# A change to a kernel

A Trainium2 kernel in raw Bass. Each change is traced through the code before it is run; then its result is given, and at the end why.

## The inputs

The reference program's inputs, by name, type and shape:

~~~text
x: float32 [8, 256, 512]
ctx_2048: float32 [8, 256, 512]
mask_1x1xSxS2_fc1: float32 [1, 1, 256, 256]
mask_Bx1xSxS2_ff1: float32 [8, 1, 256, 256]
L0_xattn_w_q: float32 [512, 512]
L0_xattn_w_k: float32 [512, 512]
L0_xattn_w_v: float32 [512, 512]
L0_xattn_w_o: float32 [512, 512]
L0_xattn_alpha: float32 []
L1_xattn_Wqkv0: float32 [3072, 256]
L1_xattn_Wqkv1: float32 [3072, 256]
L1_xattn_Winj0: float32 [3072, 256]
L1_xattn_Winj1: float32 [3072, 256]
L1_xattn_Wo: float32 [256, 1024]
L1_xattn_bo: float32 [256]
L1_xattn_r_w_bias: float32 [16, 64]
L2_xattn_ln1_s: float32 [512]
L2_xattn_ln1_b: float32 [512]
L2_xattn_w_qkv: float32 [512, 1536]
L2_xattn_b_qkv: float32 [1536]
L2_xattn_w_ao: float32 [512, 512]
L2_xattn_b_ao: float32 [512]
L2_xattn_ln2_s: float32 [512]
L2_xattn_ln2_b: float32 [512]
L2_xattn_w_q: float32 [512, 512]
L2_xattn_b_q: float32 [512]
L2_xattn_w_kv: float32 [512, 1024]
L2_xattn_b_kv: float32 [1024]
L2_xattn_w_co: float32 [512, 512]
L2_xattn_b_co: float32 [512]
L2_xattn_ln3_s: float32 [512]
L2_xattn_ln3_b: float32 [512]
L2_xattn_w1: float32 [512, 2048]
L2_xattn_b1: float32 [2048]
L2_xattn_w2: float32 [2048, 512]
L2_xattn_b2: float32 [512]
L3_xattn_ln1_w: float32 [512]
L3_xattn_ln1_b: float32 [512]
L3_xattn_ln2_w: float32 [512]
L3_xattn_ln2_b: float32 [512]
L3_xattn_maa_x: float32 [512]
L3_xattn_maa_w1: float32 [512, 160]
L3_xattn_maa_w2: float32 [5, 32, 512]
L3_xattn_maa_stack: float32 [1, 5, 512]
L3_xattn_time_decay: float32 [512]
L3_xattn_td_w1: float32 [512, 64]
L3_xattn_td_w2: float32 [64, 512]
L3_xattn_u: float32 [32, 16, 1]
L3_xattn_Wr: float32 [512, 512]
L3_xattn_Wk: float32 [512, 512]
L3_xattn_Wv: float32 [512, 512]
L3_xattn_Wg: float32 [512, 512]
L3_xattn_Wo: float32 [512, 512]
L3_xattn_gn_w: float32 [512]
L3_xattn_gn_b: float32 [512]
L3_xattn_ffn_maa_k: float32 [512]
L3_xattn_ffn_maa_r: float32 [512]
L3_xattn_Wfk: float32 [512, 512]
L3_xattn_Wfr: float32 [512, 512]
L3_xattn_Wfv: float32 [512, 512]
~~~

## The kernel

This version passes the check below. Parts that the changes do not touch are left out, as marked.

~~~python
from contextlib import ExitStack
import concourse.bass as bass
from concourse import mybir
P = 128
ALU = mybir.AluOpType
ACT = mybir.ActivationFunctionType
AXIS = mybir.AxisListType
F32 = mybir.dt.float32
F32R = mybir.dt.float32r
BATCH, TOK, FEAT = 8, 256, 512
TT, FT = TOK // P, FEAT // P
class Semaphores:
# ... lines 13 to 24 left out
    for s, count in sems:
# ... lines 26 to 31 left out
def context_attention(nc, semaphores, x, xT, cT, w_q, w_k, w_v, w_oT, alpha, x1):
    PAIRS = BATCH // 2
    SCALE = float(FEAT) ** -0.5
    ALL = slice(None)
    with ExitStack() as ctx:
        def sb(name, shape, dtype=F32):
            return ctx.enter_context(nc.sbuf_tensor("l0_" + name, shape, dtype))
        def parts(name, shape):
            return [sb(f"{name}_{part}", shape, F32R) for part in ("hi", "lo")]
# ... lines 41 to 43 left out
        def sem(name, credit=0):
            s = semaphores.allocate("l0_" + name)
            if credit:
                loop_sems.append((s, credit))
            return s
        def slots(name, credit=1):
            return [sem(f"{name}{u}", credit) for u in range(2)]
        wq, wk, wv, wo = (sb(n, [P, FT, FEAT]) for n in ("wq", "wk", "wv", "wo"))
# ... lines 52 to 59 left out
        pr = [sb(f"pr{u}", [P, TT, TOK]) for u in range(2)]
# ... lines 61 to 68 left out
        ps_s = ps("ps_s", [P, TT, TOK])
        ps_t = ps("ps_t", [P, TT, TOK])
        ps_d = ps("ps_d", [P, TT, FEAT])
        ident_made, w_loaded, alpha_loaded = sem("ident_made"), sem("w_loaded"), sem("alpha_loaded")
        wv_loaded = sem("wv_loaded")
# ... lines 74 to 77 left out
        stored = slots("stored", 16)
# ... lines 79 to 214 left out
        def _(act):
# ... lines 216 to 219 left out
            with act.Fori(1, PAIRS + 1) as g:
                def round_inputs(u):
                    act.wait_ge(loaded[u], 32 * g + 32)
                    act.wait_ge(scored[u], g)
                    act.activation(xs[u][0][:, :, :], xt[u][:, :, :], ACT.Copy).then_inc(rounded[u], 1)
                    act.activation(cs[u][0][:, :, :], ct[u][:, :, :], ACT.Copy).then_inc(rounded[u], 1)
# ... lines 226 to 228 left out
                def exponentials(u):
# ... lines 230 to 232 left out
                    for m in range(TT):
                        ins = act.activation(pr[u][:, m, :], ps_s[:, m, :], ACT.Exp, bias=shift[u][:, m:m + 1],
                                             scale=SCALE, accum_out=mass[u][:, m:m + 1])
# ... lines 236 to 243 left out
        def _(dve):
            dve.wait_ge(alpha_loaded, 16)
            for k, (hi, lo) in enumerate((qk, vo)):
                for m in range(FT):
                    dve.wait_ge(w_hi_kept, FT * k + m + 1)
                    dve.tensor_tensor(lo[:, m, :], w_bank(m), hi[:, m, :].bitcast(F32), ALU.subtract).then_inc(w_kept, 1)
            with dve.Fori(1, PAIRS + 1) as g:
                def keep_values(u):
                    dve.wait_ge(cv_summed[u], g + 1)
                    dve.tensor_copy(cv[u][0][:, :, :], ps_cv[:, :, :]).then_inc(cv_hi_kept[u], 1)
                    dve.wait_ge(cv_hi_kept[u], g + 1)
                    dve.tensor_tensor(cv[u][1][:, :, :], ps_cv[:, :, :], cv[u][0][:, :, :].bitcast(F32),
                                      ALU.subtract).then_inc(cv_kept[u], 1)
                def keep_queries(u):
                    dve.wait_ge(y_hi_kept[u], g + 1)
                    dve.tensor_tensor(yt[u][1][:, :, :], ps_y[:, :, :], yt[u][0][:, :, :].bitcast(F32),
                                      ALU.subtract).then_inc(y_kept[u], 1)
                def row_max(u):
                    dve.wait_ge(scored[u], g + 1)
                    dve.wait_ge(probs_made[u], g)
                    dve.tensor_reduce(top[u][:, :], ps_s[:, :, :], AXIS.X, ALU.max, negate=True).then_inc(topped[u], 1)
                    dve.wait_ge(topped[u], g + 1)
                    dve.tensor_scalar(shift[u][:, :], top[u][:, :], SCALE, None, ALU.mult).then_inc(shifted[u], 1)
                def keep_turned(u):
# ... lines 268 to 271 left out
                    dve.tensor_tensor(prT[u][1][:, :, :], ps_t[:, :, :], prT[u][0][:, :, :].bitcast(F32),
                                      ALU.subtract).then_inc(turned_kept[u], 1)
                    dve.reciprocal(gain[u][:, :], mass[u][:, :]).then_inc(inverted[u], 1)
                    dve.wait_ge(inverted[u], g + 1)
                    dve.tensor_scalar(gain[u][:, :], gain[u][:, :], alpha_col[:, 0:1], None, ALU.mult).then_inc(gained[u], 1)
                def add(u):
# ... lines 278 to 280 left out
                    dve.wait_ge(stored[u], 16 * g)
                    for m in range(TT):
                        ins = dve.scalar_tensor_tensor(out=res[u][:, m, :], in0=ps_d[:, m, :], scalar=gain[u][:, m:m + 1],
                                                       in1=xn[u][:, m, :], op0=ALU.mult, op1=ALU.add)
                    ins.then_inc(added[u], 1)
                keep_queries(0)
                keep_values(0)
                keep_queries(1)
                row_max(0)
                keep_values(1)
                keep_turned(0)
                row_max(1)
# ... lines 293 to 305 stand in the diff
        def ps(name, shape):
            return ctx.enter_context(nc.psum_tensor("l1_" + name, shape, F32))
        loop_sems = []
        def sem(name, per_unit=0):
            s = semaphores.allocate("l1_" + name)
# ... lines 311 to 319 stand in the diff
        ident, mean_of = sb("ident", [P, P]), sb("mean_of", [P, P])
        zu = [sb(f"zu{u}", [P, SLOTS, FEAT]) for u in range(2)]
        x_hi, x_lo = ([sb(f"x_{n}{u}", [P, SLOTS, FEAT], F32R) for u in range(2)] for n in ("hi", "lo"))
# ... lines 323 to 325 left out
        pr = [sb(f"pr{t}", [P, 2, FEAT]) for t in range(QT)]
        pT = [sb(f"pT{h}", [P, QT, FEAT]) for h in range(2)]
        top, mass, inv = (sb(n, [P, QT, 2]) for n in ("top", "mass", "inv"))
        o_hi, o_lo = ([sb(f"o_{n}{u}", [P, FEAT], F32R) for u in range(2)] for n in ("hi", "lo"))
        acc = sb("acc", [P, BATCH, CT, FEAT])
        ps_s = ps("ps_s", [P, 2, 2, FEAT])
# ... lines 332 to 339 stand in the diff
        q_summed, q_kept, k_summed, k_kept, v_summed, v_kept = (
            sem(n, 1) for n in ("q_summed", "q_kept", "k_summed", "k_kept", "v_summed", "v_kept"))
        scored, exped, turned = sem("scored", 2 * QT), sem("exped", 2 * QT), sem("turned", 2 * QT)
        topped, inverted, scaled = sem("topped", QT), sem("inverted", QT), sem("scaled", QT)
# ... lines 344 to 351 stand in the diff
        def zu_there(g, b):
            return at(g, BATCH // 2, b // 2, 32)
        def own(h):
            return slice(h * DH, (h + 1) * DH)
        def each_pass(eng, unit):
            with eng.Fori(1, PAIRS) as g:
                for b in range(BATCH):
                    unit(g, b, lambda d: True)
            for b in range(BATCH):
                unit(PAIRS, b, lambda d: b + d < BATCH)
        def batch_rows(a, b):
            return a[b, :, :].rearrange("(t p) n -> p t n", p=P)
        def pair_of(a, g):
            return a[g, :, :] if isinstance(g, int) else a[bass.ds(g, 1), :, :].rearrange("o p n -> p (o n)")
# ... lines 366 to 375 stand in the diff
                sp.dma_start(qb[:, :], pair_of(q_bias, g)).then_inc(qb_loaded, 16)
            def load_zu(b):
# ... lines 378 to 391 stand in the diff
            for b in range(BATCH):
                sp.dma_start(acc[:, b, :, :], batch_rows(z, b)).then_inc(acc_loaded, 16)
            def unit(g, b, there):
                if there(3):
# ... lines 396 to 414 stand in the diff
        def _(pe):
            pe.wait_ge(ident_made, 2)
            def project(part, bank, b):
                for half in range(2):
                    here = slice(half * TOK, (half + 1) * TOK)
                    for s in range(SLOTS):
                        for w, x in ((w_lo, x_hi), (w_hi, x_lo), (w_hi, x_hi)):
                            mm = pe.matmul(bank[:, here], w[:, part, half * SLOTS + s, :], x[b % 2][:, s, here],
                                           start=(s == 0 and w is w_lo), stop=(s == SLOTS - 1 and w is w_hi and x is x_hi),
                                           skip_group_check=True)
                return mm
# ... lines 426 to 446 stand in the diff
                    pe.wait_ge(q_kept, of(g, b, 1, 0))
                    pe.wait_ge(k_kept, of(g, b, 1, 0))
                pe.wait_ge(exped, of(g, b, 2 * QT, 2 * (t - 2) + 1))
                for h in range(2):
                    pe.matmul(ps_s[:, t % 2, h, :], q[b % 2][own(h), t * P:(t + 1) * P], k[b % 2][own(h), :],
# ... lines 452 to 459 left out
            def mix(g, b, there):
# ... lines 461 to 463 left out
                pe.wait_ge(added, of(g, b - 1, CT, 0))
                if there(2):
                    pe.wait_ge(q_kept, of(g, b + 2, 1, 0))
                for t in range(QT):
                    for h in range(2):
                        mm = pe.matmul(ps_a[own(h), :], v[b % 2][:, t, own(h)], pT[h][:, t, :],
                                       start=(t == 0), stop=(t == QT - 1), skip_group_check=True)
                        if t == QT - 1:
                            mm.then_inc(mixed, 1)
            def contract_output(g, b, there):
# ... lines 474 to 476 left out
                for m, bank in enumerate((ps_a, ps_b)):
                    if m == 1:
                        pe.wait_ge(added, of(g, b - 1, CT, 1))
                        if there(2):
# ... lines 481 to 483 left out
                                       stop=(w is wo_hi and o is o_hi))
                    mm.then_inc(y_summed, 1)
            queries(1, 0)
# ... lines 487 to 495 stand in the diff
            score(1, 0, 3)
            turn(1, 0, 0)
            values(1, 1)
            turn(1, 0, 1)
            def unit(g, b, there):
                if there(1):
# ... lines 502 to 504 left out
                if there(2):
                    pe.wait_ge(added, of(g, b - 1, CT, 0))
                    queries(g, b + 2)
                turn(g, b, 3)
                if there(2):
                    pe.wait_ge(added, of(g, b - 1, CT, 1))
# ... lines 511 to 524 left out
            def means(b):
                pe.wait_ge(added, of(PAIRS, b, CT, 1))
                if b >= 2:
                    pe.wait_ge(centred, b - 1)
                for m in range(CT):
                    mm = pe.matmul(ps_s[:, b % 2, 0, :], mean_of[:, :], acc[:, b, m, :], start=(m == 0), stop=(m == CT - 1))
                mm.then_inc(means_summed, 1)
            def variances(b):
                pe.wait_ge(squared, b + 1)
# ... lines 534 to 540 stand in the diff
                    means(b)
                if b >= 1:
                    variances(b - 1)
# ... lines 544 to 550 stand in the diff
                act.wait_ge(y_summed, of(g, -1, CT, 1))
# ... lines 552 to 558 stand in the diff
                    act.wait_ge(qb_loaded, 16 * g + 16 if b else 16)
                act.wait_ge(q_summed, of(g, b, 1, 0))
                act.activation(q[b % 2][:, :], ps_a[:, :], ACT.Identity, bias=qb[:, 0:1]).then_inc(q_kept, 1)
            def keep_keys(g, b):
                act.wait_ge(k_summed, of(g, b, 1, 0))
                act.activation(k[b % 2][:, :], ps_b[:, :], ACT.Copy, scale=SCALE).then_inc(k_kept, 1)
            def exponentials(g, b, t):
                act.wait_ge(topped, of(g, b, QT, t))
                act.wait_ge(turned, of(g, b - 1, 2 * QT, 2 * t + 1))
                for h in range(2):
                    act.activation(pr[t][:, h, :], ps_s[:, t % 2, h, :], ACT.Exp, bias=top[:, t, h:h + 1],
                                   accum_out=mass[:, t, h:h + 1]).then_inc(exped, 1)
            def keep_turned(g, b, t):
                act.wait_ge(turned, of(g, b, 2 * QT, 2 * t))
                act.activation(pT[0][:, :, t * P:(t + 1) * P], ps_t[0][:, :, :], ACT.Copy).then_inc(turned_kept[0], 1)
            def round_output(g, b):
# ... lines 575 to 586 stand in the diff
            keep_keys(1, 1)
            exponentials(1, 0, 2)
            keep_turned(1, 0, 0)
            exponentials(1, 0, 3)
            keep_turned(1, 0, 1)
            round_inputs(1, 2)
# ... lines 593 to 598 stand in the diff
                if there(2):
                    keep_queries(g, b + 2)
                keep_turned(g, b, 3)
                if there(2):
# ... lines 603 to 605 left out
                if there(3):
                    round_inputs(g, b + 3)
                round_output(g, b)
                if b == 5 and there(BATCH):
                    round_w(0, g + 1)
                if there(1):
                    exponentials(g, b + 1, 2)
                    keep_turned(g, b + 1, 0)
                    exponentials(g, b + 1, 3)
                    keep_turned(g, b + 1, 1)
                if b == 5 and there(BATCH):
# ... lines 617 to 640 stand in the diff
            pool.memset(eps[:, :], 1e-5).then_inc(eps_made, 1)
            def split_inputs(g, b):
                pool.wait_ge(x_rounded, of(g, b, 1, 0))
                pool.tensor_tensor(x_lo[b % 2][:, :, :], zu[b % 2][:, :, :], x_hi[b % 2][:, :, :].bitcast(F32),
                                   ALU.subtract).then_inc(x_split, 1)
            def scale(g, b, t):
# ... lines 647 to 653 stand in the diff
            split_inputs(1, 2)
            def unit(g, b, there):
                if there(1):
                    scale(g, b + 1, 0)
                    scale(g, b + 1, 1)
                if there(3):
                    split_inputs(g, b + 3)
                if there(1):
# ... lines 662 to 676 stand in the diff
                dve.wait_ge(wo_rounded, 1 * g)
                dve.tensor_tensor(wo_lo[:, :], wo_raw[:, :], wo_hi[:, :].bitcast(F32), ALU.subtract).then_inc(wo_split, 1)
            def tops(g, b, t):
                dve.wait_ge(scored, of(g, b, 2 * QT, 2 * t + 1))
                dve.tensor_reduce(top[:, t, :], ps_s[:, t % 2, :, :], AXIS.X, ALU.max, negate=True).then_inc(topped, 1)
# ... lines 682 to 684 left out
            def keep_turned(g, b, t):
                dve.wait_ge(turned, of(g, b, 2 * QT, 2 * t + 1))
                dve.tensor_copy(pT[1][:, :, t * P:(t + 1) * P], ps_t[1][:, :, :]).then_inc(turned_kept[1], 1)
            def keep_values(g, b):
                dve.wait_ge(v_summed, of(g, b, 1, 0))
                dve.tensor_copy(v[b % 2][:, :, :].rearrange("p t d -> p (t d)"), ps_b[:, :]).then_inc(v_kept, 1)
            def split_output(g, b):
                dve.wait_ge(o_rounded, of(g, b, 1, 0))
                dve.tensor_tensor(o_lo[b % 2][:, :], ps_a[:, :], o_hi[b % 2][:, :].bitcast(F32), ALU.subtract).then_inc(o_split, 1)
            def add(g, b):
                dve.wait_ge(acc_loaded, 16 * BATCH)
                for m, bank in enumerate((ps_a, ps_b)):
                    dve.wait_ge(y_summed, of(g, b, CT, m))
                    dve.wait_ge(added, of(g, b - BATCH, CT, m))
                    if isinstance(g, int):
                        ins = dve.scalar_tensor_tensor(out=acc[:, b, m, :], in0=bank[:, :], scalar=bo_col[:, m:m + 1],
                                                       in1=acc[:, b, m, :], op0=ALU.add, op1=ALU.add)
# ... lines 702 to 714 stand in the diff
            inverse(1, 0, 2)
            inverse(1, 0, 3)
            keep_values(1, 1)
            keep_turned(1, 0, 1)
            dve.wait_ge(bo_loaded, 16)
            def unit(g, b, there):
# ... lines 721 to 726 stand in the diff
                    inverse(g, b + 1, 1)
                keep_turned(g, b, 3)
                if b == 0:
                    split_wo(g)
                split_output(g, b)
                if there(1):
# ... lines 733 to 745 left out
                if b == 5 and there(BATCH):
                    split_w(1, g + 1)
            each_pass(dve, unit)
            for b in range(BATCH):
                dve.wait_ge(means_summed, b + 1)
                dve.wait_ge(added, of(PAIRS, b, CT, 1))
# ... lines 752 to 757 stand in the diff
class Near:
    def __init__(self, b, count):
        self.prev, self.cur, self.next, self.after = (i // BATCH if 0 <= i < count else None for i in (b - 1, b, b + 1, b + 2))
def token_attentions(nc, semaphores, layers):
    HEADS, DH = 16, 32
    GROUP = P // DH
    GROUPS = HEADS // GROUP
    STEPS = 2 * GROUPS
    RING = 4
# ... lines 767 to 769 left out
    SCALE = DH ** -0.5
    UNITS = ("Q0", "Q1", "K0", "K1", "V0", "V1")
    NU = len(UNITS)
    with ExitStack() as ctx:
        def sb(name, shape, dtype=F32):
            return ctx.enter_context(nc.sbuf_tensor(f"tok_{name}", shape, dtype))
# ... lines 776 to 778 left out
        def sem(name, per_batch=0):
            s = semaphores.allocate(f"tok_{name}")
            if per_batch:
                loop_sems.append((s, 2 * per_batch))
            return s
        ws = {n: sb("ws" + n, [P, FT, FEAT]) for n in "QK"}
        ws["V"], ws["O"] = ws["Q"], ws["K"]
        w_hi, w_lo = ({n: sb(f"w_{part}{n}", [P, FT, FEAT], F32R) for n in "QKVO"} for part in ("hi", "lo"))
# ... lines 787 to 797 left out
        rstd, offset = sb("rstd", [P, TT]), sb("offset", [P, TT])
# ... lines 799 to 804 left out
        pr = [sb(f"pr{i}", [P, 2, TT, TOK]) for i in range(RING)]
        pT = [sb(f"pT{i}", [P, 2, TT, TOK]) for i in range(2)]
# ... lines 807 to 811 left out
        cx_hi, cx_lo = ([sb(f"cx_{part}{u}", [P, FT, TOK], F32R) for u in range(2)] for part in ("hi", "lo"))
        ps_s = ps("ps_s", [P, GROUP, TT, TOK])
# ... lines 814 to 817 left out
        w_loaded, w_rounded, w_split = ({n: sem(f"w_{what}_{n}") for n in "QKVO"} for what in ("loaded", "rounded", "split"))
        x_loaded, mask_loaded = ([sem(f"{n}_loaded{u}") for u in range(2)] for n in ("x", "mask"))
        c_loaded, c_rounded, c_split = (sem("c_" + n) for n in ("loaded", "rounded", "split"))
        ln_turned, ln_rounded, ln_full, ln_split = sem("ln_turned", 1), sem("ln_rounded", 2), sem("ln_full", 2), sem("ln_split", 1)
        stored = sem("stored", 16)
# ... lines 823 to 827 left out
        scored, inverted, mixed, share_kept, mixed_kept, ctx_rounded, ctx_split = (
# ... lines 829 to 860 left out
        def _(sp):
# ... lines 862 to 875 left out
            def load_mask(g, b, i):
                sp.wait_ge(masked, step(g, b - 1, -1))
                source = tiles(layers[i].mask, g, b - i * BATCH) if layers[i].masks > 1 else tiles(layers[i].mask, 1, 0)
# ... lines 879 to 927 left out
        def _(pool):
# ... lines 929 to 933 left out
            def root(g, b):
                pool.wait_ge(counted, at(g, 8, b * 4 + 3))
                pool.wait_ge(normalised, at(g, 2, b - 1))
                pool.tensor_tensor(rstd[:, :], var_eps[:, :], half_power[:, :], ALU.pow).then_inc(powered, 1)
# ... lines 938 to 981 left out
        def _(pe):
# ... lines 983 to 991 left out
            def fill(g, b, unit, i):
# ... lines 993 to 1004 left out
                for j in range(1 if n == "V" else 2):
                    f = 2 * half_of + j
                    for k, (weight, rows) in enumerate(terms):
# ... lines 1008 to 1011 left out
                        for t in range(FT):
                            first, last = k == 0 and t == 0, k == 2 and t == FT - 1
# ... lines 1014 to 1118 left out
        def _(act):
# ... lines 1120 to 1144 left out
            def round_rows(g, b, i):
                act.wait_ge(ln_turned, at(g, 2, b))
                for bank in range(2):
                    if bank == 1:
                        act.wait_ge(ln_full, at(g, 4, 2 * b))
                    for f in (2 * bank, 2 * bank + 1):
                        ins = act.activation(lnT_hi[:, f, :], ps_t[:, bank, f % 2, :], ACT.Identity, bias=ln_sb[i][:, 1, f:f + 1],
                                             scale=ln_sb[i][:, 0, f:f + 1])
# ... lines 1153 to 1249 left out
        def _(dve):
# ... lines 1251 to 1283 left out
            def keep_values(g, b, m, i):
                dve.wait_ge(filled, unit_at(g, b, f"V{m}"))
                dve.wait_ge(mixed, group(g, b - 2, GROUPS - 1))
                dve.wait_ge(rows_loaded, ROWS_DONE * (i + 1))
                dve.tensor_tensor(v[b % 2][:, m, :], ps_p[:, :, :].rearrange("p a b -> p (a b)"), rows_sb[:, 0, :],
                                  ALU.add).then_inc(fill_kept, 1)
# ... lines 1290 to 1399 left out
def token_mlp(nc, semaphores, x, w1_d, w2_d, ln_cols, b1, b2, out):
    HID = 4 * FEAT
    CHUNKS = HID // (2 * P)
    RING = 4
# ... lines 1404 to 1408 left out
        def sb(name, shape, dtype=F32):
            return ctx.enter_context(nc.sbuf_tensor("mlp_" + name, shape, dtype))
# ... lines 1411 to 1413 left out
        def sem(name, per_batch=0):
            s = semaphores.allocate("mlp_" + name)
            if per_batch:
                loop_sems.append((s, 2 * per_batch))
            return s
# ... lines 1419 to 1423 left out
        stats, moments, var_eps, rstd = sb("stats", [P, TT, 6]), sb("moments", [P, TT, 2]), sb("var_eps", [P, TT]), sb("rstd", [P, TT])
        xn = sb("xn", [P, TT, FEAT])
        ln_raw = sb("ln_raw", [P, FT, TOK])
        ln_hi, ln_lo = ([sb(f"ln_{n}{u}", [P, FT, TOK], F32R) for u in range(2)] for n in ("hi", "lo"))
        pre_ring, cube_ring = sb("pre", [P, RING, 2, TOK]), sb("cube", [P, RING, 2, TOK])
        pre, cube = ([ring[:, i, :, :] for i in range(RING)] for ring in (pre_ring, cube_ring))
        hid_hi, hid_lo = ([sb(f"hid_{n}{i}", [P, 2, TOK], F32R) for i in range(RING)] for n in ("hi", "lo"))
# ... lines 1431 to 1439 left out
        loaded, stored = [sem(f"loaded{u}") for u in range(2)], sem("stored", 16)
        counted, powered, normalised, biased = sem("counted", 4), sem("powered", 1), sem("normalised", 1), sem("biased", 1)
        turned, turned_kept, ln_rounded, ln_split = sem("turned", 2), sem("turned_kept", 2), sem("ln_rounded", 2), sem("ln_split", 2)
        h_summed, squared, squared1, cubed, bent, gelled, hid_rounded, hid_split = (
            sem(n, CHUNKS) for n in ("h_summed", "squared", "squared1", "cubed", "bent", "gelled", "hid_rounded", "hid_split"))
# ... lines 1445 to 1672 left out
def recurrent_block(nc, semaphores, x, state, w, cols, maa_w1, maa_w2, td_w1, td_w2, select, spread, head_sum, group_mean, out):
    GROUP = 16
# ... lines 1675 to 1689 left out
    SUB, HALF = 4, P // 2
    STEPS = GROUP
    with ExitStack() as ctx:
        def sb(name, shape, dtype=F32):
            return ctx.enter_context(nc.sbuf_tensor("rec_" + name, shape, dtype))
# ... lines 1695 to 1697 left out
        def sem(name, per_batch=0):
            s = semaphores.allocate("rec_" + name)
            if per_batch:
                loop_sems.append((s, 2 * per_batch))
            return s
        def of(b, per_batch, k, unit=1):
            return at(b + 2, per_batch, k, unit)
        wt = {n: sb("w_" + n, [P, FT, FEAT]) for n in WEIGHTS}
# ... lines 1706 to 1709 left out
        mean_of = sb("mean_of", [P, P])
# ... lines 1711 to 1713 left out
        ident, half_power, eps = sb("ident", [P, P]), sb("half_power", [P, TT]), sb("eps", [P, 1])
        xin = sb("xin", [P, TT, FEAT])
        stats, moments, var_eps, rstd, shift = (
# ... lines 1717 to 1742 left out
        w_loaded, ident_made, const_made = sem("w_loaded"), sem("ident_made"), sem("const_made")
        x_loaded, st_loaded, z_loaded, stored = sem("x_loaded"), sem("st_loaded"), sem("z_loaded"), sem("stored", 16)
# ... lines 1745 to 1755 left out
        squared, inverted, rooted, og_scaled, og_affine, gated = (
            sem("squared", 1), sem("inverted", 1), sem("rooted", 1), sem("og_scaled", 1), sem("og_affine", 1), sem("gated", 1))
# ... lines 1758 to 2056 left out
        def _(act):
# ... lines 2058 to 2062 left out
            def normalise(i, b, dst, rows):
                act.wait_ge(powered[i], of(b, 2, 1))
                for m in range(TT):
                    ins = act.activation(dst[:, m, :], rows[:, m, :], ACT.Identity, bias=shift[i][:, m:m + 1],
                                         scale=rstd[i][:, m:m + 1])
                ins.then_inc(normalised[i], 1)
            def a_unit(b, s, unit):
# ... lines 2070 to 2089 left out
                elif unit[0] == "T":
                    for j in range(2):
                        c = 2 * half + j
                        ins = act.activation(xaT[:, c, 1:TOK + 1], ps_a[:, j, :], ACT.Identity, bias=col[:, LN1_B, c:c + 1],
                                             scale=col[:, LN1_W, c:c + 1])
# ... lines 2095 to 2109 left out
                elif unit[0] == "V":
                    here = slice(2 * half, 2 * half + 2)
# ... lines 2112 to 2124 left out
            def z_unit(b, s, unit):
# ... lines 2126 to 2145 left out
                elif unit == "N2":
                    act.wait_ge(og_scaled, of(b, 1, 0))
                    for c in range(FT):
                        ins = act.activation(ogs[s][:, c, :], ogs[s][:, c, :], ACT.Identity, bias=col[:, GN_B, c:c + 1],
                                             scale=col[:, GN_W, c:c + 1])
                    ins.then_inc(og_affine, 1)
                elif unit[0] == "T":
# ... lines 2153 to 2159 left out
                    for j in range(2):
                        c = 2 * half + j
                        ins = act.activation(xcT[:, c, 1:TOK + 1], ps_z[:, j, :], ACT.Identity, bias=col[:, LN2_B, c:c + 1],
                                             scale=col[:, LN2_W, c:c + 1])
# ... lines 2164 to 2183 left out
        def _(dve):
# ... lines 2185 to 2204 left out
            def a_unit(b, s, unit):
# ... lines 2206 to 2222 left out
                elif unit[0] == "V":
                    half = int(unit[1])
                    here = slice(2 * half, 2 * half + 2)
# ... lines 2226 to 2230 left out
                elif unit == "C":
                    dve.wait_ge(a_filled, of(b, NA, a_at("C")))
                    dve.tensor_tensor(bonus[s][:, :, :], bonus[s][:, :, :],
                                      bank_of(unit)[:, 0, :].unsqueeze(1).to_broadcast([P, FT, TOK]), ALU.mult).then_inc(keeps(unit), 1)
                elif unit[0] == "G":
# ... lines 2236 to 2238 left out
                    dve.scalar_tensor_tensor(out=tile, in0=tile, scalar=1.0, in1=bank_of(unit)[:, :, :], op0=ALU.add,
                                             op1=ALU.mult).then_inc(keeps(unit), 1)
            def z_unit(b, s, unit):
                half = int(unit[-1]) if unit[-1] in "01" else 0
                here = slice(2 * half, 2 * half + 2)
                if unit in Z_UNITS and unit[0] not in "TQ" and unit[:2] not in ("FK", "FR"):
                    dve.wait_ge(z_filled, of(b, NZ, z_at(unit)))
                if unit == "E":
                    dve.tensor_tensor(ogs[s][:, :, :], ogs[s][:, :, :], ps_z[:, 0, :].unsqueeze(1).to_broadcast([P, FT, TOK]),
                                      ALU.subtract).then_inc(z_kept, 1)
# ... lines 2249 to 2251 left out
                elif unit == "N3":
                    dve.wait_ge(og_affine, of(b, 1, 0))
                    dve.wait_ge(keeps("G1"), kept_by(b, "G1"))
                    dve.scalar_tensor_tensor(out=ogs[s][:, :, :], in0=ogs[s][:, :, :], scalar=0.5, in1=g2[s][:, :, :], op0=ALU.mult,
                                             op1=ALU.mult).then_inc(gated, 1)
# ... lines 2257 to 2265 left out
                elif unit[:2] == "FV":
                    row = sq_rows[:, half, :]
                    dve.scalar_tensor_tensor(out=row, in0=row, scalar=1.0, in1=ps_z[:, :, :].rearrange("p a n -> p (a n)"),
                                             op0=ALU.add, op1=ALU.mult).then_inc(z_kept, 1)
            def step(b, s, j, _):
# ... lines 2271 to 2277 left out
                dve.tensor_tensor(ps_v[j % 2][:, :, :], ps_v[j % 2][:, :, :], kT[s][:, :, 0:TOK], ALU.mult).then_inc(kv_made, 1)
# ... lines 2279 to 2284 left out
            def inner(b, s, j, batch_before):
                def add(b, s, half):
                    here = slice(2 * half, 2 * half + 2)
                    dve.wait_ge(summed, of(b, STEPS, 8 * half + 7))
                    dve.wait_ge(keeps("C"), kept_by(b, "C"))
                    dve.tensor_tensor(ogs[s][:, here, :], ps_acc[:, :, :], ogs[s][:, here, :], ALU.add).then_inc(og_made, 1)
# ... lines 2291 to 2295 left out
def build(nc, semaphores, ap, out):
    def between(name):
        return nc.dram_tensor(name, (BATCH, TOK, FEAT), F32, kind="Internal").ap()
    x1, x2, x3, x4, x5 = (between(f"x{i}") for i in range(1, 6))
# ... lines 2300 to 2306 stand in the diff
        AttentionLayer(x2, ap["mask_self"], 1, ap["L2_ln1"], (*(self_w[:, i * FEAT:(i + 1) * FEAT] for i in range(3)), ap["L2_xattn_w_ao"]),
                       ap["L2_qk1"], (ap["L2_bv1"], ap["L2_bo1"]), x3),
        AttentionLayer(x3, ap["mask_cross"], BATCH, ap["L2_ln2"], (ap["L2_xattn_w_q"], *(cross_w[:, i * FEAT:(i + 1) * FEAT] for i in range(2)),
                                                                  ap["L2_xattn_w_co"]),
                       ap["L2_qk2"], (ap["L2_bv2"], ap["L2_bo2"]), x4, ap["cT"])))
    semaphores.clear()
    token_mlp(nc, semaphores, x4, ap["L2_xattn_w1"], ap["L2_xattn_w2"], ap["L2_ln3"], ap["L2_b1"], ap["L2_b2"], x5)
    semaphores.clear()
    weights = {n: ap[f"L3_W{n}T"] for n in ("r", "k", "v", "g", "o", "fk", "fr", "fv")}
    recurrent_block(nc, semaphores, x5, ap["L3_state"], weights, *(ap["L3_" + n] for n in
                    ("cols", "maa_w1", "maa_w2", "td_w1", "td_w2", "select", "spread", "head_sum", "group_mean")), out)
def lay_out(np, a):
    out = {}
    def put(name, array):
        out[name] = np.ascontiguousarray(array)
# ... lines 2322 to 2330 left out
    if "L2_xattn_w_ao" in a:
# ... lines 2332 to 2342 left out
        put("L2_bv1", d["b_qkv"][2 * FEAT:].reshape(1, FEAT))
        put("L2_bv2", d["b_kv"][FEAT:].reshape(1, FEAT))
        put("L2_bo1", d["b_ao"].reshape(1, FEAT))
        put("L2_bo2", d["b_co"].reshape(1, FEAT))
        put("L2_b1", col(d["b1"]))
        put("L2_b2", d["b2"].reshape(1, FEAT))
    if "L1_xattn_Wo" in a:
        heads, d = a["L1_xattn_r_w_bias"].shape
# ... lines 2351 to 2358 stand in the diff
    if "L3_xattn_Wr" in a:
        d = {n[len("L3_xattn_"):]: v for n, v in a.items() if n.startswith("L3_xattn_")}
        group, heads = 16, P // 16
        by_feature = np.arange(FEAT).reshape(FT, heads, 4, 4).transpose(2, 0, 3, 1).reshape(-1)
        for n in ("Wr", "Wk", "Wfk", "Wfr", "Wfv"):
            put("L3_" + n + "T", d[n].T)
        for n in ("Wv", "Wg"):
            put("L3_" + n + "T", d[n].T[:, by_feature])
# ... lines 2367 to 2382 left out
        first = c[:, 2:2 + group].reshape(BATCH, FT, P, group)
# ... lines 2384 to 2404 left out
~~~

## The check

Each version is built for the chip and then run in the instruction-level simulator with its race detector on. The run must end, and the outputs must be finite and agree with the reference within bounds. A version can fail by a data race, a semaphore race, a deadlock, NaN or inf, wrong values, a read of memory that it has not written, or a refusal by the build. The simulator fills memory that was never written with NaN and refuses most reads of bytes that still belong to an earlier tile. The race detector takes semaphore waits and drains, with what follows from them, as order. Queue order serves between TensorE's matmuls and transposes, except in the row-tile case below; on another engine it does not order a compute instruction's write after an earlier compute instruction's read, whatever the distance. It also counts as data races, when nothing orders them, two engines on one PSUM bank and 32-partition quadrant, reads included; two matmuls from different row tiles of one tiling mode into one bank and quadrant; and two Pool instructions in which different Q7 cores both read or both write the same 16 partitions, the cores being counted from each operand's start partition. A wait on an engine's compute instruction covers its earlier compute instructions. Most reads of SBUF or PSUM bytes last written under another tensor's name are refused, padding included.

## Change 1, to the kernel above

~~~diff
--- before.py
+++ after.py
@@ -293,13 +293,14 @@
                 add(0)
                 keep_turned(1)
                 add(1)
-def channel_attention(nc, semaphores, z, c, w_qk, w_v, w_o, bo, q_bias, out):
+def channel_attention(nc, semaphores, z, c, w_qkv, w_o, bo, q_bias, out):
     HEADS, DH = 16, 64
     PAIRS = HEADS // 2
     QT = FEAT // P
     CT = TOK // P
     SLOTS = 2 * CT
     SCALE = DH ** -0.5
+    HALF = BATCH // 2
     with ExitStack() as ctx:
         def sb(name, shape, dtype=F32):
             return ctx.enter_context(nc.sbuf_tensor("l1_" + name, shape, dtype))
@@ -311,9 +312,8 @@
             if per_unit:
                 loop_sems.append((s, BATCH * per_unit))
             return s
-        w_raw = sb("w_raw", [P, 2, 2 * SLOTS, P])
-        w_hi, w_lo = (sb("w_" + n, [P, 2, 2 * SLOTS, P], F32R) for n in ("hi", "lo"))
-        wv = sb("wv", [P, 2 * SLOTS, P])
+        w_raw = sb("w_raw", [P, 3, 2 * SLOTS, P])
+        w_hi, w_lo = (sb("w_" + n, [P, 3, 2 * SLOTS, P], F32R) for n in ("hi", "lo"))
         wo_raw = sb("wo_raw", [P, TOK])
         wo_hi, wo_lo = (sb("wo_" + n, [P, TOK], F32R) for n in ("hi", "lo"))
         qb, bo_col, eps = sb("qb", [P, 1]), sb("bo_col", [P, CT]), sb("eps", [P, 1])
@@ -332,8 +332,8 @@
         ps_t = [ps(f"ps_t{h}", [P, QT, P]) for h in range(2)]
         ps_a, ps_b = ps("ps_a", [P, FEAT]), ps("ps_b", [P, FEAT])
         ident_made, mean_made, eps_made = sem("ident_made"), sem("mean_made"), sem("eps_made")
-        w_loaded, wv_loaded, wo_loaded, qb_loaded, bo_loaded, acc_loaded = (
-            sem(n + "_loaded") for n in ("w", "wv", "wo", "qb", "bo", "acc"))
+        wo_loaded, qb_loaded, bo_loaded, acc_loaded = (sem(n + "_loaded") for n in ("wo", "qb", "bo", "acc"))
+        w_loaded = [sem(f"w_loaded{part}") for part in range(3)]
         w_rounded, w_split, wo_rounded, wo_split = (sem(n) for n in ("w_rounded", "w_split", "wo_rounded", "wo_split"))
         zu_loaded = [sem(f"zu_loaded{u}", 16) for u in range(2)]
         x_rounded, x_split = sem("x_rounded", 1), sem("x_split", 1)
@@ -344,8 +344,9 @@
         turned_kept = [sem(f"turned_kept{h}", QT) for h in range(2)]
         mixed, o_rounded, o_split = sem("mixed", 2), sem("o_rounded", 1), sem("o_split", 1)
         y_summed, added = sem("y_summed", CT), sem("added", CT)
-        means_summed, centred, squared, vars_summed, logged, rooted, normed, stored = (
-            sem(n) for n in ("means_summed", "centred", "squared", "vars_summed", "logged", "rooted", "normed", "stored"))
+        means_summed, centred, squared, vars_summed, logged, rooted, stored = (
+            sem(n) for n in ("means_summed", "centred", "squared", "vars_summed", "logged", "rooted", "stored"))
+        normed = [sem(f"normed{i}") for i in range(2)]
         block = ctx.enter_context(nc.Block())
         def of(g, b, per_unit, k):
             return at(g, BATCH * per_unit, b * per_unit + k)
@@ -366,10 +367,9 @@
         @block.sync
         def _(sp):
             open_loop(sp, loop_sems)
-            def load_w(g):
-                sp.dma_start(w_raw[:, :, :, :].rearrange("p a s o -> p (a s o)"), pair_of(w_qk, g)).then_inc(w_loaded, 16)
-            def load_wv(g):
-                sp.dma_start(wv[:, :, :].rearrange("p s o -> p (s o)"), pair_of(w_v, g)).then_inc(wv_loaded, 16)
+            def load_w(g, part):
+                source = w_qkv[g, :, part, :] if isinstance(g, int) else w_qkv[bass.ds(g, 1), :, part, :].rearrange("o p n -> p (o n)")
+                sp.dma_start(w_raw[:, part, :, :].rearrange("p s o -> p (s o)"), source).then_inc(w_loaded[part], 16)
             def load_wo(g):
                 sp.dma_start(wo_raw[:, :], pair_of(w_o, g)).then_inc(wo_loaded, 16)
             def load_qb(g):
@@ -378,14 +378,14 @@
                 for src, a in enumerate((z, c)):
                     sp.dma_start(zu[b % 2][:, src * CT:(src + 1) * CT, :], batch_rows(a, b % BATCH)).then_inc(zu_loaded[b % 2], 16)
             def reload_zu(g, b):
-                sp.wait_ge(v_summed, of(g, b - 2, 1, 0))
                 sp.wait_ge(x_split, of(g, b - 2, 1, 0))
                 load_zu(b)
-            load_w(0)
             load_zu(0)
-            load_wv(0)
+            load_w(0, 0)
+            load_w(0, 1)
+            load_zu(1)
+            load_w(0, 2)
             load_qb(0)
-            load_zu(1)
             load_wo(0)
             sp.dma_start(bo_col[:, :], bo).then_inc(bo_loaded, 16)
             reload_zu(1, 2)
@@ -396,19 +396,18 @@
                     reload_zu(g, b + 3)
                 if there(BATCH):
                     if b == 0:
-                        sp.wait_ge(w_split, 2 * g)
-                        load_w(g)
+                        sp.wait_ge(w_split, 3 * g)
+                        for part in range(3):
+                            load_w(g, part)
                     if b == 1:
                         sp.wait_ge(wo_split, 1 * g)
                         load_wo(g)
                     if b == 5:
                         sp.wait_ge(q_kept, of(g, 7, 1, 0))
                         load_qb(g)
-                        sp.wait_ge(v_summed, of(g, 7, 1, 0))
-                        load_wv(g)
             each_pass(sp, unit)
             for b in range(BATCH):
-                sp.wait_ge(normed, b + 1)
+                sp.wait_ge(normed[b // HALF], b % HALF + 1)
                 sp.dma_start(batch_rows(out, b), acc[:, b, :, :]).then_inc(stored, 16)
             sp.wait_ge(stored, 16 * BATCH)
         @block.tensor
@@ -426,21 +425,23 @@
             def queries(g, b):
                 pe.wait_ge(x_split, of(g, b, 1, 0))
                 if b % BATCH == 0:
-                    pe.wait_ge(w_split, 2 * g + 1 if b else 1)
+                    pe.wait_ge(w_split, 3 * g + 1 if b else 1)
                 project(0, ps_a, b).then_inc(q_summed, 1)
             def keys(g, b):
                 if b % BATCH == 0:
-                    pe.wait_ge(w_split, 2 * g + 2 if b else 2)
+                    pe.wait_ge(w_split, 3 * g + 2 if b else 2)
                 project(1, ps_b, b).then_inc(k_summed, 1)
             def values(g, b):
-                pe.wait_ge(zu_loaded[b % 2], zu_there(g, b))
                 pe.wait_ge(k_kept, of(g, b, 1, 0))
                 if b % BATCH == 0:
-                    pe.wait_ge(wv_loaded, 16 * g + 16 if b else 16)
+                    pe.wait_ge(w_split, 3 * g + 3 if b else 3)
                 for t in range(QT):
+                    here = slice(t * P, (t + 1) * P)
                     for s in range(SLOTS):
-                        mm = pe.matmul(ps_b[:, t * P:(t + 1) * P], zu[b % 2][:, s, t * P:(t + 1) * P],
-                                       wv[:, t // 2 * SLOTS + s, :], start=(s == 0), stop=(s == SLOTS - 1), skip_group_check=True)
+                        for x, w in ((x_hi, w_lo), (x_lo, w_hi), (x_hi, w_hi)):
+                            mm = pe.matmul(ps_b[:, here], x[b % 2][:, s, here], w[:, 2, t // 2 * SLOTS + s, :],
+                                           start=(s == 0 and w is w_lo), stop=(s == SLOTS - 1 and w is w_hi and x is x_hi),
+                                           skip_group_check=True)
                 mm.then_inc(v_summed, 1)
             def score(g, b, t):
                 if t == 0:
@@ -487,9 +488,9 @@
             keys(1, 0)
             pe.wait_ge(q_kept, of(1, 0, 1, 0))
             queries(1, 1)
-            values(1, 0)
             score(1, 0, 0)
             score(1, 0, 1)
+            values(1, 0)
             pe.wait_ge(v_kept, of(1, 0, 1, 0))
             keys(1, 1)
             score(1, 0, 2)
@@ -534,7 +535,7 @@
                 if b >= 2:
                     pe.wait_ge(logged, b - 1)
                 for m in range(CT):
-                    mm = pe.matmul(ps_s[:, b % 2, 1, :], mean_of[:, :], pr[b % 2][:, m, :], start=(m == 0), stop=(m == CT - 1))
+                    mm = pe.matmul(ps_s[:, b % 2, 1, :], mean_of[:, :], pT[b % 2][:, m, :], start=(m == 0), stop=(m == CT - 1))
                 mm.then_inc(vars_summed, 1)
             for b in range(BATCH + 1):
                 if b < BATCH:
@@ -544,7 +545,7 @@
         @block.scalar
         def _(act):
             def round_w(part, count):
-                act.wait_ge(w_loaded, 16 * count)
+                act.wait_ge(w_loaded[part], 16 * count)
                 act.activation(w_hi[:, part, :, :], w_raw[:, part, :, :], ACT.Copy).then_inc(w_rounded, 1)
             def round_wo(g):
                 act.wait_ge(wo_loaded, 16 * g)
@@ -552,7 +553,7 @@
                 act.activation(wo_hi[:, :], wo_raw[:, :], ACT.Copy).then_inc(wo_rounded, 1)
             def round_inputs(g, b):
                 act.wait_ge(zu_loaded[b % 2], zu_there(g, b))
-                act.wait_ge(k_summed, of(g, b - 2, 1, 0))
+                act.wait_ge(v_summed, of(g, b - 2, 1, 0))
                 act.activation(x_hi[b % 2][:, :, :], zu[b % 2][:, :, :], ACT.Copy).then_inc(x_rounded, 1)
             def keep_queries(g, b):
                 if b % BATCH == 0:
@@ -575,12 +576,13 @@
                 act.wait_ge(mixed, of(g, b, 2, 1))
                 act.wait_ge(y_summed, of(g, b - 2, CT, 1))
                 act.activation(o_hi[b % 2][:, :], ps_a[:, :], ACT.Copy).then_inc(o_rounded, 1)
+            round_inputs(1, 0)
             round_w(0, 1)
-            round_inputs(1, 0)
             round_w(1, 1)
+            round_inputs(1, 1)
+            round_w(2, 1)
             keep_queries(1, 0)
             keep_keys(1, 0)
-            round_inputs(1, 1)
             keep_queries(1, 1)
             exponentials(1, 0, 0)
             exponentials(1, 0, 1)
@@ -593,6 +595,9 @@
             def unit(g, b, there):
                 if there(1):
                     exponentials(g, b + 1, 0)
+                if b == 6 and there(BATCH):
+                    act.wait_ge(v_summed, of(g, 7, 1, 0))
+                    round_w(2, g + 1)
                 keep_turned(g, b, 2)
                 if there(1):
                     exponentials(g, b + 1, 1)
@@ -617,24 +622,17 @@
                     round_w(1, g + 1)
             each_pass(act, unit)
             act.wait_ge(eps_made, 1)
-            def squares(b):
-                act.wait_ge(centred, b + 1)
-                if b >= 2:
-                    act.wait_ge(vars_summed, b - 1)
-                act.activation(pr[b % 2][:, :, :], acc[:, b, :, :], ACT.Square).then_inc(squared, 1)
+            def logarithm(b):
+                act.wait_ge(vars_summed, b + 1)
+                act.activation(pr[b // 2][:, b % 2, :], ps_s[:, b % 2, 1, :], ACT.Ln, bias=eps[:, 0:1]).then_inc(logged, 1)
             def root(b):
-                act.wait_ge(vars_summed, b + 1)
-                if b >= 2:
-                    act.wait_ge(normed, b - 1)
-                rstd = pr[2][:, b % 2, :]
-                act.activation(rstd, ps_s[:, b % 2, 1, :], ACT.Ln, bias=eps[:, 0:1]).then_inc(logged, 1)
                 act.wait_ge(logged, b + 1)
-                act.activation(rstd, rstd, ACT.Exp, scale=-0.5).then_inc(rooted, 1)
-            for b in range(BATCH + 1):
-                if b < BATCH:
-                    squares(b)
-                if b >= 1:
-                    root(b - 1)
+                act.activation(pr[b // 2][:, b % 2, :], pr[b // 2][:, b % 2, :], ACT.Exp, scale=-0.5).then_inc(rooted, 1)
+            for first in (0, HALF):
+                for b in range(first, first + HALF):
+                    logarithm(b)
+                for b in range(first, first + HALF):
+                    root(b)
         @block.gpsimd
         def _(pool):
             make_identity(pool, ident, ident_made)
@@ -647,7 +645,7 @@
                 pool.wait_ge(inverted, of(g, b, QT, t))
                 pool.tensor_tensor(pr[t][:, :, :], pr[t][:, :, :], inv[:, t, :].unsqueeze(2).to_broadcast([P, 2, FEAT]),
                                    ALU.mult).then_inc(scaled, 1)
-            split_inputs(1, 0)
+            pool.wait_ge(x_split, of(1, 0, 1, 0))
             split_inputs(1, 1)
             for t in range(QT):
                 scale(1, 0, t)
@@ -662,15 +660,24 @@
                     scale(g, b + 1, 2)
                     scale(g, b + 1, 3)
             each_pass(pool, unit)
+            def squares(b):
+                pool.wait_ge(centred, b + 1)
+                if b < 2:
+                    pool.wait_ge(mixed, of(PAIRS, BATCH - 1, 2, 1))
+                else:
+                    pool.wait_ge(vars_summed, b - 1)
+                pool.tensor_tensor(pT[b % 2][:, 0:CT, :], acc[:, b, :, :], acc[:, b, :, :], ALU.mult).then_inc(squared, 1)
             for b in range(BATCH):
+                squares(b)
+            for b in range(HALF):
                 pool.wait_ge(rooted, b + 1)
-                pool.tensor_tensor(acc[:, b, :, :], acc[:, b, :, :], pr[2][:, b % 2, :].unsqueeze(1).to_broadcast([P, CT, FEAT]),
-                                   ALU.mult).then_inc(normed, 1)
+                pool.tensor_tensor(acc[:, b, :, :], acc[:, b, :, :], pr[b // 2][:, b % 2, :].unsqueeze(1).to_broadcast([P, CT, FEAT]),
+                                   ALU.mult).then_inc(normed[0], 1)
         @block.vector
         def _(dve):
             dve.memset(mean_of[:, :], 1.0 / TOK).then_inc(mean_made, 1)
             def split_w(part, count):
-                dve.wait_ge(w_rounded, 2 * count + part - 1)
+                dve.wait_ge(w_rounded, 3 * count + part - 2)
                 dve.tensor_tensor(w_lo[:, part, :, :], w_raw[:, part, :, :], w_hi[:, part, :, :].bitcast(F32),
                                   ALU.subtract).then_inc(w_split, 1)
             def split_wo(g):
@@ -702,13 +709,16 @@
                     else:
                         ins = dve.tensor_tensor(acc[:, b, m, :], bank[:, :], acc[:, b, m, :], ALU.add)
                     ins.then_inc(added, 1)
+            dve.wait_ge(x_rounded, of(1, 0, 1, 0))
+            dve.tensor_tensor(x_lo[0][:, :, :], zu[0][:, :, :], x_hi[0][:, :, :].bitcast(F32), ALU.subtract).then_inc(x_split, 1)
             split_w(0, 1)
             split_w(1, 1)
-            keep_values(1, 0)
+            split_w(2, 1)
             tops(1, 0, 0)
             tops(1, 0, 1)
             inverse(1, 0, 0)
             inverse(1, 0, 1)
+            keep_values(1, 0)
             tops(1, 0, 2)
             tops(1, 0, 3)
             keep_turned(1, 0, 0)
@@ -721,6 +731,8 @@
                 if there(1):
                     tops(g, b + 1, 0)
                     tops(g, b + 1, 1)
+                if b == 6 and there(BATCH):
+                    split_w(2, g + 1)
                 keep_turned(g, b, 2)
                 if there(1):
                     inverse(g, b + 1, 0)
@@ -752,6 +764,10 @@
                 for m in range(CT):
                     ins = dve.tensor_tensor(acc[:, b, m, :], acc[:, b, m, :], ps_s[:, b % 2, 0, :], ALU.subtract)
                 ins.then_inc(centred, 1)
+            for b in range(HALF, BATCH):
+                dve.wait_ge(rooted, b + 1)
+                dve.tensor_tensor(acc[:, b, :, :], acc[:, b, :, :], pr[b // 2][:, b % 2, :].unsqueeze(1).to_broadcast([P, CT, FEAT]),
+                                  ALU.mult).then_inc(normed[1], 1)
 class AttentionLayer:
     def __init__(self, x, mask, masks, ln, w, qk, rows, out, cT=None):
         self.x, self.mask, self.masks, self.ln, self.w, self.qk, self.rows, self.out, self.cT = x, mask, masks, ln, w, qk, rows, out, cT
@@ -2300,7 +2316,7 @@
     context_attention(nc, semaphores, ap["x"], ap["xT"], ap["cT"], ap["L0_xattn_w_q"], ap["L0_xattn_w_k"], ap["L0_xattn_w_v"],
                       ap["L0_w_oT"], ap["L0_xattn_alpha"], x1)
     semaphores.clear()
-    channel_attention(nc, semaphores, x1, ap["c"], *(ap["L1_" + n] for n in ("w_qk", "w_v", "w_o", "bo", "q_bias")), x2)
+    channel_attention(nc, semaphores, x1, ap["c"], *(ap["L1_" + n] for n in ("w_qkv", "w_o", "bo", "q_bias")), x2)
     semaphores.clear()
     self_w, cross_w = ap["L2_xattn_w_qkv"], ap["L2_xattn_w_kv"]
     token_attentions(nc, semaphores, (
@@ -2351,8 +2367,7 @@
         pairs = heads * d // P
         w = np.stack([a["L1_xattn_" + n] for n in ("Wqkv0", "Winj0", "Wqkv1", "Winj1")]).reshape(2, 2, 3, pairs, P, TT, P)
         w = w.transpose(3, 6, 2, 0, 1, 5, 4).reshape(pairs, P, 3, -1)
-        put("L1_w_qk", w[:, :, :2].reshape(pairs, P, -1))
-        put("L1_w_v", w[:, :, 2])
+        put("L1_w_qkv", w)
         put("L1_w_o", a["L1_xattn_Wo"].T.reshape(pairs, P, TOK))
         put("L1_bo", a["L1_xattn_bo"].reshape(TT, P).T)
         put("L1_q_bias", a["L1_xattn_r_w_bias"].reshape(-1, P, 1))
~~~

### Trace

1. Hunks in order.
   - Signature: `w_qkv` replaces `w_qk, w_v`; `HALF` = 4.
   - `w_raw`, `w_hi`, `w_lo` go from 2 parts to 3; `wv` goes.
   - Semaphores: `w_loaded` becomes three, `wv_loaded` goes, `normed` becomes two.
   - SP: `load_w(g, part)`; `reload_zu` loses its `v_summed` wait; prologue order; `w_split` count 3*g; output waits.
   - PE: `w_split` counts; `values` uses hi/lo products; `values(1, 0)` moves behind two scores; variances read `pT`.
   - ACT: `round_w` waits per part; `round_inputs` waits `v_summed`; `round_w(2, ...)` at b == 6; tail of `logarithm` and `root` over `pr`.
   - Pool: first split replaced by a wait; `squares`; normalises batches 0 to 3.
   - DVE: first input split, third weight split, `keep_values(1, 0)` later, normalises batches 4 to 7.
   - Call and host layout follow.

2. Shapes. The host array is transposed to (pairs, P, 3, 2, 2, TT, P) and reshaped to (8, 128, 3, 1024). One part of `w_raw` is 2*SLOTS*P = 8*128 = 1024 elements, so `w_qkv[g, :, part, :]` matches `"p s o -> p (s o)"`. With a register index, `o` has size 1, so `"o p n -> p (o n)"` merges nothing real. Call and signature agree: z, c, w_qkv, w_o, bo, q_bias, out. Growth is 12 - 4 = 8 KiB per partition. The printed tensors (`zu` 16, `x` 32, `w` 36, `pr` 16, `pT` 16, `acc` 32, `o` 8, others small) stay well under the roughly 208 KiB the Trainium skill's SBUF page gives.

3. Weight counts. DVE prologue makes `w_split` 1, 2, 3 through `3 * count + part - 2` = 1, 2, 3 on `w_rounded`, and ACT makes those with parts 0, 1, 2 in that order. In pass g = 1, part 1 comes at the end of unit 5 and part 2 in unit 6, with `round_w(2, 2)` giving `w_rounded` = 6 and the DVE wait 3*2+2-2 = 6. The call `split_w(0, g + 1)` is among lines left out; ACT's part 0 is at b == 5 before part 1. PE waits 3g+1, 3g+2, 3g+3 for batch 8. These counts agree.

4. Is `w_raw` refilled too early? SP at b == 0 waits `w_split >= 3 * g`; at g = 1 that is 3, all three splits. Each split followed its rounding, so both readers are done. Each `w_loaded[part]` gets one DMA per pass, with the next issued only after the earlier value was consumed.

5. Is `w_hi[:, 2]` overwritten while `values` reads it? ACT at b == 6 first does `act.wait_ge(v_summed, of(g, 7, 1, 0))`, the last user in the pass. `w_lo[:, 2]` is written by DVE after that rounding. The next user, `values(g, 8)`, waits `3 * g + 3`. Could that hang? PE's prologue puts `values(1, 1)` ahead of unit 0, so steady units would issue batch b+2; the unit body is left out. On that pattern `values(7)` belongs to unit 5, before ACT unit 6 needs it, and `values(8)` sits late in unit 6 behind DVE's split there. SP loaded part 2 at b == 0. No cycle appears in the printed lines.

6. `x_hi` and `x_lo` now have a later reader. `round_inputs(g, b)` waits `v_summed` of b-2; PE's queue order puts queries and keys of b-2 before it. `split_inputs(b)` waits `x_rounded(b)`, hence the same point. For (1, 0) the wait is 8-2+1 = 7 against a credit of 8. In unit b, `round_inputs(b + 3)` needs `v_summed(b + 1)`, whose matmuls precede that unit for b = 0 (`values(1, 1)`). Do `values` lack a wait for `x_lo`? `queries(g, b)` comes earlier on PE and waits `x_split(b)`, covering both parts.

7. `zu` is now read only by ACT and by the splitter. `sp.wait_ge(x_split, of(g, b - 2, 1, 0))` covers the splitter, which itself waited for `x_rounded`. The removed `v_summed` wait guarded a PE read that is gone.

8. `x_split` has two incrementing engines. Can a wait be met by either? DVE brings it from the credit 8 to 9; Pool first does `pool.wait_ge(x_split, of(1, 0, 1, 0))`, i.e. 9, and only then produces 10. The order is fixed. DVE's increment follows `x_rounded` 9, which follows a DMA that SP issues after `open_loop`, so the credit is ordered too. The next write of `x_lo[0]`, by Pool for batch 2, follows `v_summed(1, 0)`, and PE had waited on DVE's 9.

9. The new `values` matmuls: for t = 0, s = 0 the first term is (x_hi, w_lo) with start true; the last, s = 3, is (x_hi, w_hi) with stop. That is 12 matmuls per 128-column slice. The start of t = 1 clears the bank's bits, but t = 0 is complete and its data stays, as the Trainium skill's PSUM page says only bits are cleared. Slots `t // 2 * SLOTS + s` match `project`'s `half * SLOTS + s`. All operands are F32R, written by ACT, DVE or Pool under those names. The omitted lo·lo product is small.

10. Prologue run. PE: queries 0, keys 0, wait `q_kept`, queries 1, score 0 and 1, values 0, wait `v_kept`, keys 1. ACT: both inputs and three weights rounded, then `keep_queries(1, 0)`, `keep_keys(1, 0)`, `keep_queries(1, 1)`, exponentials 0 and 1. DVE: tops 0 and 1, inverse 0 and 1, then `keep_values(1, 0)`. Scores precede values on PE, so tops can proceed; `inverse(1, 0, 1)` needs only ACT's exponentials. `ps_b` passes key, `k_kept`, value, `v_kept`, key. No wait points backwards.

11. Tail, `squares` on Pool. For b = 0 and 1 the wait is `mixed` of (PAIRS, 7), index 1, the last matmul reading either `pT`. For b = 2 to 7, `vars_summed >= b - 1` means variances(b-2) has read `pT[b % 2]`. Operands are SBUF F32 at partition 0, so Pool is legal and each core keeps its own partitions. PE reads `pT[b % 2][:, m, :]`, m = 0 and 1, after `squared >= b + 1`; exactly `0:CT` was written.

12. `pr[b // 2][:, b % 2, :]` gives eight distinct slots. `logarithm(b)` waits `vars_summed`, a PE instruction behind every turn that read `pr`, and so behind Pool's scaling. `root` waits `logged` for its same-engine read. Variances(6) waits `logged >= 5`; ACT does logs 0 to 3, roots 0 to 3, then log 4, and those roots need only logs. Banks (b%2, 0) and (b%2, 1) are separate, and PE rewrites the latter only after `logged >= b - 1`.

13. Does Pool write `acc[:, b]` while its own `squares(b)` read is unordered? Queue order would not suffice. `pool.wait_ge(rooted, b + 1)` follows ACT's wait on `vars_summed`, which follows PE's wait on `squared >= b + 1`, raised by that very read. The same chain orders DVE's writes for 4 to 7 behind Pool's read and its own centring. Pool finishes all squares first: squares(7) needs `vars_summed >= 6`, variances(5) needs `logged >= 4`, i.e. log 3. No dependence on a normalised batch.

14. SP waits `normed[0]` 1 to 4 (Pool), then `normed[1]` 1 to 4 (DVE), one engine per semaphore. DMA reads of `acc` follow.

15. No fault found. The riskiest new access is Pool overwriting `acc` that it earlier squared, closed by `pool.wait_ge(rooted, b + 1)`. The residual doubt is the left-out unit bodies on PE and DVE that place `values(b + 2)` and `split_w(0, g + 1)`. The forecast is a pass.

Verdict before the run: it passes the check (chance of passing: 89 in 100).

### Result

The version passed the check. It also gave the right result on a Trainium2 chip.

## Why change 1 passed

A near version failed with a semaphore race:

~~~text
SemaphoreRace: Pool (I-4858) increments semaphore 117:l1_x_split from 9 to 10 and is not ordered after SP (I-696)'s wait for it >= 9, which can be met by DVE (I-5142) (incremented it to 9) and also by this update: on hardware the wait may pass after either.
~~~

From that version to this one:

~~~diff
--- before.py
+++ after.py
@@ -646,4 +646,5 @@
                 pool.tensor_tensor(pr[t][:, :, :], pr[t][:, :, :], inv[:, t, :].unsqueeze(2).to_broadcast([P, 2, FEAT]),
                                    ALU.mult).then_inc(scaled, 1)
+            pool.wait_ge(x_split, of(1, 0, 1, 0))
             split_inputs(1, 1)
             for t in range(QT):
~~~

Two engines now raise `x_split`: DVE makes the first increment after `dve.wait_ge(x_rounded, of(1, 0, 1, 0))`, and Pool makes the later ones in `split_inputs`. The credit is 8, so 9 must mean that DVE has split batch 0. SP relies on it in `reload_zu(1, 2)`, where `sp.wait_ge(x_split, of(g, b - 2, 1, 0))` is likely the wait the message names, and then refills `zu[0]`. PE's `queries(1, 0)` relies on it for `x_lo[0]`.

The line that keeps this right is `pool.wait_ge(x_split, of(1, 0, 1, 0))` ahead of `split_inputs(1, 1)`. Pool cannot raise the count until DVE's increment has made it 9, so no Pool increment can satisfy a wait for 9.

The near version lacks exactly that line. There Pool (I-4858) waits only for `x_rounded` of batch 1, which does not order it after DVE's subtraction (I-5142). The message says SP's wait (I-696) could be met by either. By the code, a Pool increment landing first could let SP overwrite `zu[0]` before DVE reads it; that order was not run. The deciding rule, that a wait must not be satisfiable by different unordered increments, comes from the check and the message.

The trace in hindsight. The forecast was right. Step 8 decided it: it asked whether either engine could meet a wait on `x_split`, quoted Pool's wait, and counted 8, 9, 10. The near version's message confirms that question and the 9-to-10 increment. Step 15 instead ranked Pool's overwrite of `acc` as riskiest; its ordering chain also stands in the code.

Steps 5 and 10 rested partly on left-out lines: the placement of `values` in PE's unit, and the body of `inverse`. Step 12 also relied on the unprinted wait before `turn` reads `pr`. The pass settles the doubt in step 15 about PE's and DVE's unit bodies for this run.

To carry over. When a change moves one increment of a shared counting semaphore to another engine, check that the next increment is ordered after the moved one, or else after every wait for the earlier value, so that no such wait can be met by the later increment in place of the moved one.
